# Ordering of the mid-kernel turn's PSUM writes on TensorE against the attention pipeline's use of the same bank

A Trainium2 kernel in raw Bass, reviewed for correctness before it was run.

## The reference

~~~python
import numpy as np
import jax
import jax.numpy as jnp
def _softmax(x, axis=-1):
    return jax.nn.softmax(x, axis=axis)
def _gelu(x):
    return jax.nn.gelu(x, approximate=True)
def _silu(x):
    return jax.nn.silu(x)
def _sigmoid(x):
    return jax.nn.sigmoid(x)
def _layernorm(x, axis=-1, eps=1e-05):
    m = jnp.mean(x, axis=axis, keepdims=True)
    v = jnp.var(x, axis=axis, keepdims=True)
    return (x - m) / jnp.sqrt(v + eps)
def _scatter_add(tgt, idx, src, axis=0):
    return tgt.at[idx].add(src)
def _segment_sum(src, seg, n):
    return jax.ops.segment_sum(src, seg, n)
kernel_name = 'mk_macaron_d1_jaxref_r8_287038'
def setup_inputs(seed: int=0):
    np.random.seed(seed)
    _w = jnp.asarray
    def _L0_attn_setup():
        import jax, jax.numpy as jnp
        import numpy as np
        N_HEADS = 1
        LATENT_DIM = 128
        SCALE = 1.0 / float(np.sqrt(LATENT_DIM * N_HEADS))
        key = jax.random.key(seed)
        kx, kq, ko = jax.random.split(key, 3)
        B, S, D = (4, 512, 128)
        x = jax.random.normal(kx, (B, S, D), dtype=jnp.float32)
        w_qkv = jax.random.normal(kq, (3 * N_HEADS * (LATENT_DIM // N_HEADS), D), dtype=jnp.float32) * 0.02
        w_o = jax.random.normal(ko, (LATENT_DIM, N_HEADS * (LATENT_DIM // N_HEADS)), dtype=jnp.float32) * 0.02
        return {'x': x, 'w_qkv': w_qkv, 'w_o': w_o}
    _L0_attn_in = _L0_attn_setup()
    def _L0_ffn_setup():
        import jax, jax.numpy as jnp
        import numpy as np
        DIM = 128
        DEPTH = 6
        HEADS = 16
        DIM_HEAD = 64
        WINDOW = 32
        INNER = HEADS * DIM_HEAD
        DIM_INNER = int(DIM * 4 * 2 / 3)
        QK_SCALE = 8.0
        def shift_tokens(t):
            a, s = jnp.split(t, 2, -1)
            s = jnp.pad(s, ((0, 0), (1, 0), (0, 0)))[:, :-1]
            return jnp.concatenate([a, s], -1)
        def l2norm(t):
            return t / jnp.maximum(jnp.linalg.norm(t, axis=-1, keepdims=True), 1e-12)
        def rotate_half(x):
            x1, x2 = jnp.split(x, 2, -1)
            return jnp.concatenate([-x2, x1], -1)
        def rotary_tables(n):
            half = jnp.arange(0, DIM_HEAD, 2, dtype=jnp.float32)
            inv_freq = 1.0 / 10000.0 ** (half / DIM_HEAD)
            t = jnp.arange(n, dtype=jnp.float32)
            freqs = t[:, None] * inv_freq[None, :]
            freqs = jnp.concatenate([freqs, freqs], -1)
            base_scale = (half + 0.4 * DIM_HEAD) / (1.4 * DIM_HEAD)
            power = (t - n // 2) / (WINDOW // 2)
            scale = base_scale[None, :] ** power[:, None]
            scale = jnp.concatenate([scale, scale], -1)
            return (freqs, scale)
        def local_attention(q, k, v):
            b, h, n, d = q.shape
            w = WINDOW
            nw = n // w
            bq = q.reshape(b, h, nw, w, d)
            bk = k.reshape(b, h, nw, w, d)
            bv = v.reshape(b, h, nw, w, d)
            def look(t):
                p = jnp.pad(t, ((0, 0), (0, 0), (1, 0), (0, 0), (0, 0)))
                return jnp.concatenate([p[:, :, :nw], p[:, :, 1:]], axis=3)
            bk2, bv2 = (look(bk), look(bv))
            seq = jnp.arange(n).reshape(nw, w)
            seq_p = jnp.pad(seq, ((1, 0), (0, 0)), constant_values=-1)
            jt = jnp.concatenate([seq_p[:nw], seq_p[1:]], axis=1)
            it = seq[:, :, None]
            jb = jt[:, None, :]
            mask = (it < jb) | (it > jb + w) | (jb == -1)
            sim = jnp.einsum('bhwie,bhwje->bhwij', bq, bk2) * QK_SCALE
            sim = jnp.where(mask, -jnp.finfo(sim.dtype).max, sim)
            attn = jax.nn.softmax(sim, -1)
            out = jnp.einsum('bhwij,bhwje->bhwie', attn, bv2)
            return out.reshape(b, h, n, d)
        def attn_layer(x, Wqkv, qs, ksc, Wo):
            b, n, _ = x.shape
            qkv = x @ Wqkv
            q, k, v = jnp.split(qkv, 3, -1)
            sh = lambda t: t.reshape(b, n, HEADS, DIM_HEAD).transpose(0, 2, 1, 3)
            q, k, v = (sh(q), sh(k), sh(v))
            q = l2norm(q) * qs
            k = l2norm(k) * ksc
            freqs, scale = rotary_tables(n)
            cos, sin = (jnp.cos(freqs), jnp.sin(freqs))
            q = q * cos * scale + rotate_half(q) * sin * scale
            inv = 1.0 / scale
            k = k * cos * inv + rotate_half(k) * sin * inv
            out = local_attention(q, k, v)
            out = out.transpose(0, 2, 1, 3).reshape(b, n, INNER)
            return out @ Wo
        def ffn_layer(x, g, bln, W1, b1, W2, b2):
            mu = x.mean(-1, keepdims=True)
            var = ((x - mu) ** 2).mean(-1, keepdims=True)
            xn = (x - mu) / jnp.sqrt(var + 1e-05) * g + bln
            hg = xn @ W1 + b1
            a, gate = jnp.split(hg, 2, -1)
            return a * jax.nn.gelu(gate, approximate=False) @ W2 + b2
        key = jax.random.key(seed)
        ks = jax.random.split(key, 8)
        B, N = (2, 256)
        init = lambda k, shape: jax.random.normal(k, shape, jnp.float32) * 0.02
        return {'x': jax.random.normal(ks[0], (B, N, DIM), jnp.float32), 'Wqkv': init(ks[1], (DEPTH, DIM, 3 * INNER)), 'q_scale': jnp.ones((DEPTH, DIM_HEAD), jnp.float32), 'k_scale': jnp.ones((DEPTH, DIM_HEAD), jnp.float32), 'Wo': init(ks[2], (DEPTH, INNER, DIM)), 'ln_g': jnp.ones((DEPTH, DIM), jnp.float32), 'ln_b': jnp.zeros((DEPTH, DIM), jnp.float32), 'W1': init(ks[3], (DEPTH, DIM, 2 * DIM_INNER)), 'b1': jnp.zeros((DEPTH, 2 * DIM_INNER), jnp.float32), 'W2': init(ks[4], (DEPTH, DIM_INNER, DIM)), 'b2': jnp.zeros((DEPTH, DIM), jnp.float32)}
    _L0_ffn_in = _L0_ffn_setup()
    _d = {'L0_attn_x': _L0_attn_in['x'], 'L0_attn_w_qkv': _L0_attn_in['w_qkv'], 'L0_attn_w_o': _L0_attn_in['w_o'], 'L0_ffn_Wqkv': _L0_ffn_in['Wqkv'], 'L0_ffn_q_scale': _L0_ffn_in['q_scale'], 'L0_ffn_k_scale': _L0_ffn_in['k_scale'], 'L0_ffn_Wo': _L0_ffn_in['Wo'], 'L0_ffn_ln_g': _L0_ffn_in['ln_g'], 'L0_ffn_ln_b': _L0_ffn_in['ln_b'], 'L0_ffn_W1': _L0_ffn_in['W1'], 'L0_ffn_b1': _L0_ffn_in['b1'], 'L0_ffn_W2': _L0_ffn_in['W2'], 'L0_ffn_b2': _L0_ffn_in['b2']}
    _x0 = _d['L0_attn_x']
    _d['L0_attn_x'] = jax.random.normal(jax.random.fold_in(jax.random.key(seed), 1), (4, 512, 128), dtype=_x0.dtype)
    del _x0
    return _d
def reference(L0_attn_x, L0_attn_w_qkv, L0_attn_w_o, L0_ffn_Wqkv, L0_ffn_q_scale, L0_ffn_k_scale, L0_ffn_Wo, L0_ffn_ln_g, L0_ffn_ln_b, L0_ffn_W1, L0_ffn_b1, L0_ffn_W2, L0_ffn_b2):
    def _L0_attn_ref(x, w_qkv, w_o):
        import jax, jax.numpy as jnp
        import numpy as np
        N_HEADS = 1
        LATENT_DIM = 128
        SCALE = 1.0 / float(np.sqrt(LATENT_DIM * N_HEADS))
        B, S, _ = x.shape
        qkv = jnp.einsum('bsd,fd->bsf', x, w_qkv)
        qkv = qkv.reshape(B, S, N_HEADS, 3 * LATENT_DIM).transpose(0, 2, 1, 3)
        q, k, v = jnp.split(qkv, 3, axis=-1)
        attn_logits = jnp.einsum('bhqd,bhkd->bhqk', q, k) * SCALE
        attention = jax.nn.softmax(attn_logits, axis=1)
        values = jnp.einsum('bhqk,bhkd->bhqd', attention, v)
        values = values.transpose(0, 2, 1, 3).reshape(B, S, N_HEADS * LATENT_DIM)
        return jnp.einsum('bsf,of->bso', values, w_o)
    def _L0_ffn_ref(x, Wqkv, q_scale, k_scale, Wo, ln_g, ln_b, W1, b1, W2, b2):
        import jax, jax.numpy as jnp
        import numpy as np
        DIM = 128
        DEPTH = 6
        HEADS = 16
        DIM_HEAD = 64
        WINDOW = 32
        INNER = HEADS * DIM_HEAD
        DIM_INNER = int(DIM * 4 * 2 / 3)
        QK_SCALE = 8.0
        def shift_tokens(t):
            a, s = jnp.split(t, 2, -1)
            s = jnp.pad(s, ((0, 0), (1, 0), (0, 0)))[:, :-1]
            return jnp.concatenate([a, s], -1)
        def l2norm(t):
            return t / jnp.maximum(jnp.linalg.norm(t, axis=-1, keepdims=True), 1e-12)
        def rotate_half(x):
            x1, x2 = jnp.split(x, 2, -1)
            return jnp.concatenate([-x2, x1], -1)
        def rotary_tables(n):
            half = jnp.arange(0, DIM_HEAD, 2, dtype=jnp.float32)
            inv_freq = 1.0 / 10000.0 ** (half / DIM_HEAD)
            t = jnp.arange(n, dtype=jnp.float32)
            freqs = t[:, None] * inv_freq[None, :]
            freqs = jnp.concatenate([freqs, freqs], -1)
            base_scale = (half + 0.4 * DIM_HEAD) / (1.4 * DIM_HEAD)
            power = (t - n // 2) / (WINDOW // 2)
            scale = base_scale[None, :] ** power[:, None]
            scale = jnp.concatenate([scale, scale], -1)
            return (freqs, scale)
        def local_attention(q, k, v):
            b, h, n, d = q.shape
            w = WINDOW
            nw = n // w
            bq = q.reshape(b, h, nw, w, d)
            bk = k.reshape(b, h, nw, w, d)
            bv = v.reshape(b, h, nw, w, d)
            def look(t):
                p = jnp.pad(t, ((0, 0), (0, 0), (1, 0), (0, 0), (0, 0)))
                return jnp.concatenate([p[:, :, :nw], p[:, :, 1:]], axis=3)
            bk2, bv2 = (look(bk), look(bv))
            seq = jnp.arange(n).reshape(nw, w)
            seq_p = jnp.pad(seq, ((1, 0), (0, 0)), constant_values=-1)
            jt = jnp.concatenate([seq_p[:nw], seq_p[1:]], axis=1)
            it = seq[:, :, None]
            jb = jt[:, None, :]
            mask = (it < jb) | (it > jb + w) | (jb == -1)
            sim = jnp.einsum('bhwie,bhwje->bhwij', bq, bk2) * QK_SCALE
            sim = jnp.where(mask, -jnp.finfo(sim.dtype).max, sim)
            attn = jax.nn.softmax(sim, -1)
            out = jnp.einsum('bhwij,bhwje->bhwie', attn, bv2)
            return out.reshape(b, h, n, d)
        def attn_layer(x, Wqkv, qs, ksc, Wo):
            b, n, _ = x.shape
            qkv = x @ Wqkv
            q, k, v = jnp.split(qkv, 3, -1)
            sh = lambda t: t.reshape(b, n, HEADS, DIM_HEAD).transpose(0, 2, 1, 3)
            q, k, v = (sh(q), sh(k), sh(v))
            q = l2norm(q) * qs
            k = l2norm(k) * ksc
            freqs, scale = rotary_tables(n)
            cos, sin = (jnp.cos(freqs), jnp.sin(freqs))
            q = q * cos * scale + rotate_half(q) * sin * scale
            inv = 1.0 / scale
            k = k * cos * inv + rotate_half(k) * sin * inv
            out = local_attention(q, k, v)
            out = out.transpose(0, 2, 1, 3).reshape(b, n, INNER)
            return out @ Wo
        def ffn_layer(x, g, bln, W1, b1, W2, b2):
            mu = x.mean(-1, keepdims=True)
            var = ((x - mu) ** 2).mean(-1, keepdims=True)
            xn = (x - mu) / jnp.sqrt(var + 1e-05) * g + bln
            hg = xn @ W1 + b1
            a, gate = jnp.split(hg, 2, -1)
            return a * jax.nn.gelu(gate, approximate=False) @ W2 + b2
        for i in range(DEPTH):
            x = attn_layer(shift_tokens(x), Wqkv[i], q_scale[i], k_scale[i], Wo[i]) + x
            x = ffn_layer(shift_tokens(x), ln_g[i], ln_b[i], W1[i], b1[i], W2[i], b2[i]) + x
        return x
    x = L0_attn_x
    x = x + 0.5 * _L0_ffn_ref(_layernorm(x, axis=-1), L0_ffn_Wqkv, L0_ffn_q_scale, L0_ffn_k_scale, L0_ffn_Wo, L0_ffn_ln_g, L0_ffn_ln_b, L0_ffn_W1, L0_ffn_b1, L0_ffn_W2, L0_ffn_b2)
    x = x + _L0_attn_ref(_layernorm(x, axis=-1), L0_attn_w_qkv, L0_attn_w_o)
    x = x + 0.5 * _L0_ffn_ref(_layernorm(x, axis=-1), L0_ffn_Wqkv, L0_ffn_q_scale, L0_ffn_k_scale, L0_ffn_Wo, L0_ffn_ln_g, L0_ffn_ln_b, L0_ffn_W1, L0_ffn_b1, L0_ffn_W2, L0_ffn_b2)
    return x
_drawn_inputs = setup_inputs
def setup_inputs(seed=0):
    import zlib
    import numpy as np
    out = dict(_drawn_inputs(seed))
    spreads = {'L0_ffn_q_scale': (1.0, 0.6),
     'L0_ffn_k_scale': (1.0, 0.6),
     'L0_ffn_ln_g': (1.0, 0.6),
     'L0_ffn_ln_b': (0.0, 0.8),
     'L0_ffn_b1': (0.0, 0.415),
     'L0_ffn_b2': (0.0, 0.1)}
    factors = {'L0_ffn_W1': 3.544}
    for name, (base, spread) in spreads.items():
        noise = np.random.default_rng([zlib.crc32(name.encode()), seed]).standard_normal(out[name].shape)
        drawn = base * np.exp(spread * noise) if base else spread * noise
        out[name] = jnp.asarray(drawn.astype(out[name].dtype))
    for name, factor in factors.items():
        out[name] = (out[name] * factor).astype(out[name].dtype)
    return out
~~~

## The kernel before

This version failed with a data race:

~~~text
PsumBankConflict: PSUM bank conflict (core 0): Activation READ(tr1) and the earlier PE WRITE(tr1) both use PSUM bank 1, partitions 0-31, and nothing orders them: the earlier instruction is PE instruction #17407 and engine Activation is only synchronized with PE instructions through #17399. Two engines may not access one 2048-byte PSUM bank within the same 32-partition quadrant at the same time, reads included and whether or not their bytes overlap (here partitions 0-127 on PE and 0-127 on Activation): the bank is one single-ported RAM per partition and the hardware does not arbitrate. On trn2 the NEFF runs to completion and NRT reports TRAINIUM_NC_ERROR_TYPE_PSUM_COLLISION (NRT_EXEC_COMPLETED_WITH_ERR, code 1004), a colliding read can return corrupted data and a colliding Activation or DVE write is mostly dropped; measured for every pairing of a PE write, an Activation read or write and a DVE read or write in one block, clean across quadrants and across banks. Order the two with a semaphore wait, or put them on different banks. (neuron-cc's scheduler fences such pairs, in a pass concourse does not run; Tile serializes the accesses to each PSUM bank.)
Prior Instruction I-55403 :  PE Matmult out=[dt.float32@tr1_set+384:[[512, 128], [1, 128]]] in=[dt.float32@ident_set:[[128, 128], [1, 128]], dt.float32@xwhite_set+384:[[512, 128], [1, 128]]] start_tensor_calc=True stop_tensor_calc=True is_transpose=True tile_size=(128, 128) tile_position=(0, 0)  update:S[xturned]++1
[cut]
~~~

Parts that the change does not touch are left out, as marked.

~~~python
from contextlib import ExitStack
import concourse.bass as bass
import numpy as np
from concourse import mybir
F32 = mybir.dt.float32
BF16 = mybir.dt.bfloat16
F32R = mybir.dt.float32r
ALU = mybir.AluOpType
ACT = mybir.ActivationFunctionType
AX_X = mybir.AxisListType.X
P = 128
SEQS, SEQ = 4, 512
TPS = SEQ // P
DEPTH = 6
PASSES = 2
HEADS, DH = 16, 64
INNER = HEADS * DH
HALF = INNER // 2
UH = HEADS // 2
PAIRS = UH // 2
WIN = 32
WPT = P // WIN
KEYS = 2 * WIN
HID = int(P * 4 * 2 / 3)
CHUNKS = [(c, min(P, HID - c)) for c in range(0, HID, P)]
NCH = len(CHUNKS)
UPS = 2 * TPS
UPL = UPS * SEQS
LAYERS = PASSES * DEPTH
UNITS = UPL * LAYERS
SEQ_LAYERS = SEQS * LAYERS
MID, LAST = SEQS * (DEPTH - 1), SEQS * (LAYERS - 1)
QK_SCALE = 8.0
SQUARE_SCALE = 256.0
SQUARE_FLOOR = 1e-24 * SQUARE_SCALE ** 2
EPS = 1e-5
MASKED = -1e30
ONE, DMA_ONE = 1, 16
BLOCKS = 6
HS = SEQ // 2
TURN_AT, STATS_AT, WHITE_AT, BACK_AT, NORM_AT, GATED_AT, DOWN_AT, ADD_AT = 3, 4, 5, 6, 7, 8, 9, 10
LOAD_AT, HIGH_AT, LOW_AT = 2, 5, 8
HALF_AT, STATS1_AT, SUM_AT, MIX_AT, MIXED_AT, STATS2_AT, OUT_AT, BACK2_AT = 10, 11, 12, 13, 14, 14, 15, 16
TAIL = UPS + 4
BLOCK_ORDER = (0, 2, 4, 1, 3, 5)
# ... lines 46 to 70 left out
def build(nc, x, w_qkv, w_o, Wqkv, Wo, W1, W2, scales_dram, vecs_dram, rot_dram, mask_dram, ident_dram, out):
    ctx = ExitStack()
    with ctx:
        def sb(name, shape, dt=F32):
            return ctx.enter_context(nc.sbuf_tensor(name, shape, dt))
        def sem(name):
            return ctx.enter_context(nc.semaphore(name))
# ... lines 78 to 147 left out
        tr0, tr1 = (ctx.enter_context(nc.psum_tensor(n, [P, 512], F32)) for n in ("tr0", "tr1"))
        s_ps, of_ps, qk_ps = (ctx.enter_context(nc.psum_tensor(n, [P, 2, 512], F32)) for n in ("s_ps", "of_ps", "qk_ps"))
# ... lines 150 to 199 left out
        ptp_ready = sem("ptp_ready")
        pt_ready = sem("pt_ready")
        vn_ready = sem("vn_ready")
        vhead_in = [sem(f"vhead_in{h}") for h in range(2)]
# ... lines 204 to 465 left out
        def _(act):
            for released in (sq_ready, qt_ready, kt_ready, prob_ready, pt_ready, vn_ready, ot_ready, fd_ready, ftok_ready,
                             fn_hi_ready, gate_ready, guess_ready, mask_ready):
                act.sem_inc(released, ONE)
# ... lines 470 to 527 left out
            def weights_out(U):
                act.wait_ge(ptp_ready, ONE + U + 1)
                act.wait_ge(o_ready, ONE + max(0, U - 1))
                nc.scalar.activation(pt[U % 2][:, :, :].rearrange("p a n -> p (a n)"), tr1[:, :], ACT.Copy).then_inc(pt_ready, 1)
            def outputs(U):
                act.wait_ge(o_ready, ONE + U + 1)
# ... lines 534 to 819 left out
        def _(pe):
# ... lines 821 to 836 left out
            def token_sum(n, s):
                k = SEQS + 2 * s
                pe.wait_ge(pt_ready, ONE + n)
                pe.wait_ge(xshift_ready, k + 1)
                pe.wait_ge(zeros_ready, 5)
# ... lines 842 to 846 left out
            def mix(n, s):
                pe.wait_ge(pt_ready, ONE + n)
                pe.wait_ge(hsum_ready, s + 1)
                pe.wait_ge(mixt_ready, 1)
# ... lines 851 to 857 left out
                nc.tensor.matmul(dst, hi, wqkv_lo[g % 2][:, cols], start=False, stop=False)
                return nc.tensor.matmul(dst, lo, wqkv_hi[g % 2][:, cols], start=False, stop=True)
            def project_qk(U):
                pe.wait_ge(rot_parts, ONE + U)
                if U % UPS == 0:
                    pe.wait_ge(xs_split, ONE + U // UPS + 1)
                if U % UPL < 2:
                    pe.wait_ge(wqkv_split, BLOCKS * (U // UPL) + 3 * (U % UPL) + 2)
                project(qk_ps[:, 0, :], U, 0)
                project(qk_ps[:, 1, :], U, 1).then_inc(qk_ready, 1)
            def project_v(U):
                pe.wait_ge(qt_ready, ONE + U + 1)
                if U % UPL < 2:
                    pe.wait_ge(wqkv_split, BLOCKS * (U // UPL) + 3 * (U % UPL) + 3)
                project(tr0[:, :], U, 2).then_inc(v_ready, 1)
            def query_heads(U):
                h = U % 2
                pe.wait_ge(qkn_ready, ONE + U + 1)
                if live(U - 3):
                    pe.wait_ge(y_added, ONE + U - 2)
                else:
                    pe.wait_ge(vn_ready, ONE + U)
                    pe.wait_ge(mac_ready, SEQS)
                if (it := ffn_of(U - 1, GATED_AT)) is not None:
                    pe.wait_ge(hid_ready, ONE + 2 * NCH * it + 6)
                for a in range(PAIRS):
                    last = nc.tensor.transpose(tr0[:, a * P:(a + 1) * P],
                                               rot_c[h][:, 0, 2 * a:2 * a + 2, :].rearrange("p h d -> p (h d)"), ident[:, :])
                last.then_inc(qtp_ready, 1)
            def key_heads(U):
                h = U % 2
                if live(U - 2):
                    pe.wait_ge(pt_ready, ONE + U - 1)
                else:
                    pe.wait_ge(kt_ready, ONE + U)
                if (it := ffn_of(U - 1, GATED_AT)) is not None:
                    pe.wait_ge(hid_ready, ONE + 2 * NCH * (it + 1))
                if (s := mid_of(U, SUM_AT + 1)) is not None:
                    pe.wait_ge(hsum_ready, s + 1)
                if (s := mid_of(U, MIXED_AT)) is not None:
                    pe.wait_ge(mix_added, s + 1)
                if (s := mid_of(U, BACK2_AT)) is not None:
                    pe.wait_ge(mac_ready, SEQS + s + 1)
                for a in range(PAIRS):
                    last = nc.tensor.transpose(tr1[:, a * P:(a + 1) * P],
                                               rot_c[h][:, 1, 2 * a:2 * a + 2, :].rearrange("p h d -> p (h d)"), ident[:, :])
                last.then_inc(ktp_ready, 1)
            def scores(U):
                h, t = U % 2, U // 2 % TPS
                if U == 0:
                    pe.wait_ge(mask_in, 16)
                    for hp in range(2):
                        nc.tensor.matmul(s_ps[:, hp, 0:PAIRS * KEYS], ident16[:, :],
                                         mask[:, 0, :].unsqueeze(1).to_broadcast([P, 2, 2 * KEYS]),
                                         start=True, stop=False, skip_group_check=True)
                else:
                    pe.wait_ge(mask_ready, ONE + U)
                pe.wait_ge(kt_ready, ONE + U + 1)
                for a1 in range(2):
                    for gg in range(2):
                        for ws in range(2):
                            for a0 in range(2):
                                for hp in range(2):
                                    a, w, c = 2 * a1 + a0, 2 * gg + ws, 2 * ws + a0
                                    rows = slice(hp * DH, (hp + 1) * DH)
                                    at = t * P + w * WIN
                                    last = nc.tensor.matmul(
                                        s_ps[c * WIN:(c + 1) * WIN, hp, (2 * a1 + gg) * KEYS:(2 * a1 + gg + 1) * KEYS],
                                        qt[h][rows, a, w * WIN:(w + 1) * WIN], kt[h][rows, a, at:at + KEYS],
                                        start=False, stop=True, skip_group_check=True)
                last.then_inc(s_ready, 1)
            def prob_major(U):
                pe.wait_ge(probn_ready, ONE + U + 1)
                if live(U + 1):
                    pe.wait_ge(kt_ready, ONE + U + 2)
                else:
                    pe.wait_ge(pt_ready, ONE + U)
                for a in range(PAIRS):
                    last = nc.tensor.transpose(tr1[:, a * P:(a + 1) * P],
                                               prob[U % 2][:, 2 * a:2 * a + 2, :].rearrange("p g k -> p (g k)"), ident[:, :])
                last.then_inc(ptp_ready, 1)
            def weigh_values(U):
                TG, h, n = U // 2, U % 2, U + 2
                if (it := ffn_of(n, STATS_AT)) is not None:
                    pe.wait_ge(fstat_ready, it + 1)
                if (it := ffn_of(n, WHITE_AT + 1)) is not None:
                    pe.wait_ge(ftok_ready, ONE + it + 1)
                if (it := ffn_of(n, NORM_AT + 1)) is not None:
                    pe.wait_ge(fd_ready, ONE + it + 1)
                if (j := half_of(n, HALF_AT + 1)) is not None:
                    pe.wait_ge(half_added, j + 1)
                if n == 5:
                    pe.wait_ge(tw_out, 1)
                if n == 7:
                    pe.wait_ge(mixt_ready, 1)
                if (it := ffn_of(n, GATED_AT + 1)) is not None:
                    pe.wait_ge(hid_ready, ONE + 2 * NCH * (it + 1))
                if (it := ffn_of(n, ADD_AT)) is not None:
                    pe.wait_ge(xa_ready, ONE + it + 1)
                pe.wait_ge(pt_ready, ONE + U + 1)
                pe.wait_ge(vs_in[h], TG * 16 + 16 + DMA_ONE)
                pe.wait_ge(vhead_in[h], TG * 16 + 16)
                pe.wait_ge(ot_ready, ONE + U)
                for a in range(PAIRS):
                    for ws in range(2):
                        for hp in range(2):
                            for gg in range(2):
                                c, rows = 2 * ws + a % 2, slice(gg * KEYS, (gg + 1) * KEYS)
                                at = a * KEYS + ws * WIN
                                last = nc.tensor.matmul(
                                    o_ps[hp * DH:(hp + 1) * DH, gg, at:at + WIN], (vn if ws else vs)[h][rows, 2 * a + hp, :],
                                    pt[h][rows, 2 * hp + a // 2, c * WIN:(c + 1) * WIN], start=True, stop=True, skip_group_check=True)
                last.then_inc(o_ready, 1)
            def project_out(U):
                h, g = U % 2, U // UPL
                pe.wait_ge(ot_ready, ONE + U + 1)
                if live(U + 2):
                    pe.wait_ge(vn_ready, ONE + U + 3)
                else:
                    pe.wait_ge(y_added, ONE + U)
                if U % UPL == 0:
                    pe.wait_ge(wo_in, 16 * (g + 1))
                for a in range(PAIRS):
                    last = nc.tensor.matmul(tr0[:, 0:P], wo[g % 2][:, h, a, :], ot[h][:, :, a, :],
                                            start=a == 0, stop=a == PAIRS - 1)
                last.then_inc(y_ready, 1)
            def token_major(it):
                pe.wait_ge(fs_in, 32 * it + 32)
                pe.wait_ge(xa_ready, ONE + it)
                for c in range(TPS):
                    last = nc.tensor.transpose(f_ps[:, c // 2, c % 2 * P:(c % 2 + 1) * P], fs[:, c * P:(c + 1) * P], ident[:, :])
                last.then_inc(ftr_ready, 1)
            def feature_major(it):
                pe.wait_ge(ftok_ready, ONE + it + 1)
                for c in range(TPS):
                    last = nc.tensor.transpose(f_ps[:, c // 2, c % 2 * P:(c % 2 + 1) * P], ftok[:, c, :], ident[:, :])
                last.then_inc(fback_ready, 1)
            def gated(n, it):
                pe.wait_ge(fn_split, ONE + it + 1)
                pe.wait_ge(w1_split, ONE + it // SEQS + 1)
                for i in range(2 * NCH):
                    c, m = CHUNKS[i // 2]
                    half = slice((i % 2) * HS, (i % 2 + 1) * HS)
                    if i == 1:
                        pe.wait_ge(pt_ready, ONE + min(n, UNITS))
                    if i == 2:
                        pe.wait_ge(y_added, ONE + min(n - 1, UNITS))
                    if i >= 3:
                        pe.wait_ge(hid_ready, ONE + 2 * NCH * it + i - 2)
                    for part in range(2):
                        dst = (gated_gate if part else gated_up)[i % 3][0:m, :]
                        cols = slice(part * HID + c, part * HID + c + m)
                        nc.tensor.matmul(dst, w1_hi[:, cols], fn_hi[:, half], start=True, stop=False)
                        nc.tensor.matmul(dst, w1_hi[:, cols], fn_lo[:, half], start=False, stop=False)
                        last = nc.tensor.matmul(dst, w1_lo[:, cols], fn_hi[:, half], start=False, stop=True)
                    last.then_inc(gated_ps, 1)
            def down(n, it):
                pe.wait_ge(ot_ready, ONE + min(n - 1, UNITS))
                pe.wait_ge(w2_in, 16 * NCH * (it // SEQS + 1))
                pe.wait_ge(hid_ready, ONE + 2 * NCH * (it + 1))
                for j, (c, m) in enumerate(CHUNKS):
                    for i in range(2):
                        last = nc.tensor.matmul(f_ps[:, i, :], w2[0:m, j, :], hid[j][0:m, i * HS:(i + 1) * HS],
                                                start=j == 0, stop=j == NCH - 1)
                last.then_inc(fy_ready, 1)
            for s in range(SEQS):
                turn(s, start_ps[s])
            for n in slots:
                after_gated = (it := ffn_of(n - 1, GATED_AT)) is not None
                if after_gated and not live(n):
                    pe.wait_ge(hid_ready, ONE + 2 * NCH * (it + 1))
                if live(n + 2):
                    project_qk(n + 2)
                if live(n):
                    query_heads(n)
                    key_heads(n)
                if live(n - 2):
                    weigh_values(n - 2)
                if live(n):
                    project_v(n)
                    scores(n)
                if (it := ffn_of(n, DOWN_AT)) is not None:
                    down(n, it)
                if live(n - 1):
                    prob_major(n - 1)
                if live(n - 2):
                    project_out(n - 2)
                if (it := ffn_of(n, TURN_AT)) is not None:
                    token_major(it)
                if (it := ffn_of(n, BACK_AT)) is not None:
                    feature_major(it)
                if (it := ffn_of(n, GATED_AT)) is not None:
                    gated(n, it)
                if (j := half_of(n, HALF_AT)) is not None:
                    half_turn(j)
                if (s := mid_of(n, SUM_AT)) is not None:
                    token_sum(n, s)
                if (s := mid_of(n, MIX_AT)) is not None:
                    mix(n, s)
                if (s := mid_of(n, OUT_AT)) is not None:
                    turn(SEQS + s, tr1[:, :])
                if n == 3:
                    pe.wait_ge(mid_w_in, 32)
                    nc.tensor.transpose(f_ps[:, 0, 0:P], wo_rows[:, :], ident[:, :]).then_inc(tw_ready, 1)
                if n == 5:
                    pe.wait_ge(tw_out, 1)
                    nc.tensor.matmul(f_ps[:, 0, 0:P], wqkv_rows[:, :], woT[:, :], start=True, stop=True).then_inc(mixt_ps, 1)
def layer_vectors(ln_g, ln_b, b1, b2):
    out = np.zeros((P, DEPTH, 3 + 2 * NCH), np.float32)
    for i, v in enumerate((ln_g, ln_b, b2)):
        out[:, :, i] = v.T
    for part in range(2):
        for j, (c, n) in enumerate(CHUNKS):
            out[0:n, :, 3 + part * NCH + j] = b1[:, part * HID + c:part * HID + c + n].T
    return out
def wo_rows_by_pair(w):
    return w.reshape(DEPTH, HEADS // 2, P, P).transpose(0, 2, 1, 3).reshape(DEPTH, P, -1)
def kernel(**inputs):
    import ml_dtypes
    from concourse import bacc
    from concourse.bass_utils import run_bass_kernel_spmd
    given = {name.removeprefix("L0_"): np.asarray(a) for name, a in inputs.items()}
    x = given["attn_x"]
    nc = bacc.Bacc("TRN2", target_bir_lowering=False, num_devices=1)
    arrays = {
        "x_dram": x.reshape(-1, P),
        "w_qkv_dram": given["attn_w_qkv"],
        "w_o_dram": given["attn_w_o"],
        "layer_wqkv_dram": given["ffn_Wqkv"],
        "layer_wo_dram": wo_rows_by_pair(given["ffn_Wo"]),
        "layer_w1_dram": given["ffn_W1"],
        "layer_w2_dram": given["ffn_W2"],
        "layer_scales_dram": np.stack([given["ffn_q_scale"], given["ffn_k_scale"]], 1),
        "layer_vectors_dram": layer_vectors(*(given["ffn_" + n] for n in ("ln_g", "ln_b", "b1", "b2"))),
        "rotary_base_dram": rotary_base().reshape(P, -1),
        "score_mask_dram": score_mask().astype(ml_dtypes.bfloat16),
        "identity_dram": np.eye(P, dtype=np.float32),
    }
    arrays = {name: np.ascontiguousarray(a) for name, a in arrays.items()}
    args = [nc.dram_tensor(name, a.shape, mybir.dt.from_np(a.dtype), kind="ExternalInput").ap()
            for name, a in arrays.items()]
    out = nc.dram_tensor("out", (SEQS * SEQ, P), F32, kind="ExternalOutput").ap()
    build(nc, *args, out)
    r = run_bass_kernel_spmd(nc, [arrays], core_ids=[0])
    return r.results[0]["out"].reshape(x.shape)
~~~

## The change

Between the two FFN passes, each sequence's attention output is whitened and turned back to feature-major form by four PE transposes into `tr1`. That bank also carries key heads and transposed attention weights in every slot. The change makes PE wait for ScalarE to finish copying the current slot's attention weights out of `tr1` before the turn overwrites it. `token_sum` and `mix` already use the same wait for their own use of the bank.

~~~diff
--- before.py
+++ after.py
@@ -1054,8 +1054,9 @@
                     token_sum(n, s)
                 if (s := mid_of(n, MIX_AT)) is not None:
                     mix(n, s)
                 if (s := mid_of(n, OUT_AT)) is not None:
+                    pe.wait_ge(pt_ready, ONE + n)
                     turn(SEQS + s, tr1[:, :])
                 if n == 3:
                     pe.wait_ge(mid_w_in, 32)
                     nc.tensor.transpose(f_ps[:, 0, 0:P], wo_rows[:, :], ident[:, :]).then_inc(tw_ready, 1)
~~~

## The check

The check is the build for the chip, then a run in the instruction-level simulator with its race detector on. The run must end, and the outputs must be finite and agree with the reference within bounds. The ways it can end:

A. it passes
B. a data race: two accesses to the same memory (SBUF, PSUM or DRAM) that nothing orders, a PSUM bank conflict among them
C. a semaphore race: a wait that different increments can meet, or an increment or clear that is not ordered with a wait and can change what the wait sees
D. deadlock or hang: instructions wait on each other for ever, whether the build finds the cycle, the simulator stops, or the run times out
E. NaN or inf turns up in an output or on the way
F. wrong values: finite, but they differ from the reference by more than the check allows
G. a read of memory that was never written or still holds another tile's data, or an access out of bounds
H. the build refuses the kernel: no space, an operand or instruction that the hardware rules do not allow, or a check of the builder such as low-precision accumulation
I. the chip stops the program with an error

## The review, before the run

**The reported conflict.** PE order in slot n is `key_heads(n)`, `weigh_values(n-2)`, `project_v(n)`, `scores(n)`, `prob_major(n-1)`, `project_out(n-2)`, then `turn(SEQS + s, tr1[:, :])`. ScalarE was ordered only through PE #17399, and the offending write is #17407. The eight instructions between fit `project_out`'s four matmuls and the turn's four transposes, the last of which reads `xwhite` at offset 384. So #17399 is the last transpose of `prob_major(n-1)`, and the ScalarE read is `weights_out(n-1)`. `project_out` waits on `ot_ready` and `vn_ready`, and neither covers that read.

**Does the new wait cover it?** `pt_ready` starts at ONE. `weights_out(U)` adds 1 on the activation that reads `tr1`, so `weights_out(n-1)` brings it to ONE + n. The wait is `pe.wait_ge(pt_ready, ONE + n)`, which is exact.

Taking `MID` = 20 and an offset of one sequence, the first such slot is about 20·8 + 8 + 15 = 183. That needs 184, reached by `weights_out(182)`. The later ones are at about 191, 199 and 207. All lie far below UNITS = 384, so the producing unit exists and no `min` is needed.

**Semaphore race.** The shown increments of `pt_ready` are the opening `sem_inc` and the activation's increment, both on ScalarE. The semaphore only rises, and `key_heads`, `prob_major` and `gated` already wait on it. Safe.

**Deadlock.** PE now stalls until ScalarE reaches `weights_out(n-1)`. That needs `ptp_ready` from `prob_major(n-1)` and `o_ready >= ONE + n - 2`, which `weigh_values(n-3)` supplied in the previous slot. Both come before the turn in PE order.

ScalarE might still wait, directly or through another engine, for the turn before that copy. The detector's message rules this out: at the read, ScalarE was synchronised only through #17399. The wait adds no cycle at s = 0, and the shown structure repeats for s = 1 to 3.

**Other users of `tr1` around the turn.**
- Key heads of slot n: `prob_major(n-1)` waits `kt_ready >= ONE + n + 1`, so they have been read. Safe.
- Next PE write after the turn: `key_heads(n+1)` at `BACK2_AT` = 16 waits `mac_ready >= SEQS + s + 1`, one step per turn. The turn's reader should be finished by then.
- `token_sum` (12) and `mix` (13): each has the `pt_ready` wait, and the next slot's `key_heads` waits `hsum_ready` or `mix_added`. Safe.
- `gated` can fall in slot n+1. It waits `pt_ready >= ONE + min(n, UNITS)` at i = 1, and PE has already passed the `mac_ready` wait in that slot's `key_heads`. Safe.

**Other banks.** The turn writes only `tr1`. `tr0`, `of_ps`, `s_ps` and `qk_ps` keep their waits, and the earlier run exercised them up to roughly slot 183 without a report. `down` waits `ot_ready >= ONE + min(n-1, UNITS)`, so the output accumulators have been drained before it.

**Values and shapes.** No operand, dtype or arithmetic changes. Transposes overwrite, so old `tr1` contents do not leak into the turn. Previously the turn could overwrite attention weights before they were copied, and that is now excluded.

**Least trusted place.** It is the path just after the turn: the unshown reader that raises `mac_ready`, and its position in its own engine's slot n+1. If that reader stood behind a wait on `ktp_ready` of the same unit, `key_heads(n+1)` would hang. The analogous `hsum_ready` and `mix_added` handshakes completed for s = 0, which supports the pattern. The second pass and final output were not reached by the failing run, so another race or a wrong value there remains possible. Pass two reuses the schedule of pass one, and the drain waits shown are clamped to UNITS.

Chances: A 0.73, B 0.12, C 0.02, D 0.05, E 0.01, F 0.05, G 0.01, H 0.005, I 0.005.

Forecast: A.

## The result

The version failed with a data race.

~~~text
PsumBankConflict: PSUM bank conflict (core 0): PE WRITE(of_ps) and the earlier DVE READ(of_ps) both use PSUM bank 4, partitions 0-31, and nothing orders them: the earlier instruction is DVE instruction #4915 and engine PE is only synchronized with DVE instructions through #4914. Two engines may not access one 2048-byte PSUM bank within the same 32-partition quadrant at the same time, reads included and whether or not their bytes overlap (here partitions 0-127 on DVE and 0-127 on PE): the bank is one single-ported RAM per partition and the hardware does not arbitrate. On trn2 the NEFF runs to completion and NRT reports TRAINIUM_NC_ERROR_TYPE_PSUM_COLLISION (NRT_EXEC_COMPLETED_WITH_ERR, code 1004), a colliding read can return corrupted data and a colliding Activation or DVE write is mostly dropped; measured for every pairing of a PE write, an Activation read or write and a DVE read or write in one block, clean across quadrants and across banks. Order the two with a semaphore wait, or put them on different banks. (neuron-cc's scheduler fences such pairs, in a pass concourse does not run; Tile serializes the accesses to each PSUM bank.)
Prior Instruction I-34699 : DVE TensorScalarPtr wait:S[half_ps]>=7 out=[dt.float32@x0_set+1024:[[2048, 128], [1, 512]]] in=[dt.float32@of_ps_set+256:[[1024, 128], [512, 2], [1, 256]], 0.5, dt.float32@x0_set+1024:[[2048, 128], [1, 512]]] op0=AluOpType.mult reverse0=False op1=AluOpType.add reverse1=False apply_transpose=False is_tensor_scalar_addr=False is_scalar_tensor_tensor=True is_tensor_tensor_scan=False negate_second_output=False  update:S[half_added]++1
Current Instruction I-78250 :  PE Matmult wait:S[xa_ready]>=48 out=[dt.float32@of_ps_set+256:[[1024, 128], [1, 128]]] in=[dt.float32@ident_set:[[128, 128], [1, 128]], dt.float32@fs_set:[[512, 128], [1, 128]]] start_tensor_calc=True stop_tensor_calc=True is_transpose=True tile_size=(128, 128) tile_position=(0, 0) 
~~~

## The repair

A later version passed the same check. Against the failing version:

~~~diff
--- before.py
+++ after.py
@@ -1037,18 +1037,20 @@
                     project_v(n)
                     scores(n)
                 if (it := ffn_of(n, DOWN_AT)) is not None:
                     down(n, it)
                 if live(n - 1):
                     prob_major(n - 1)
                 if live(n - 2):
                     project_out(n - 2)
                 if (it := ffn_of(n, TURN_AT)) is not None:
+                    if (j := half_of(n, HALF_AT + 1)) is not None:
+                        pe.wait_ge(half_added, j + 1)
                     token_major(it)
                 if (it := ffn_of(n, BACK_AT)) is not None:
                     feature_major(it)
                 if (it := ffn_of(n, GATED_AT)) is not None:
                     gated(n, it)
                 if (j := half_of(n, HALF_AT)) is not None:
                     half_turn(j)
                 if (s := mid_of(n, SUM_AT)) is not None:
                     token_sum(n, s)
~~~

## Why

**The instruction pair.** The PE write waits `S[xa_ready]>=48` and transposes `fs` into `of_ps_set+256`. In `token_major` the wait is `pe.wait_ge(xa_ready, ONE + it)`, so `it` = 47. That is the last FFN iteration, since `SEQ_LAYERS` = 4 × 12 = 48. The write is the first transpose, `c` = 0, into `f_ps[:, 0, 0:P]`. `f_ps` must therefore be a part of `of_ps`, although its definition is left out.

The DVE read waits `S[half_ps]>=7`, adds half of `of_ps` columns that include those 128 into `x0_set+1024`, and raises `half_added`. Offset 1024 is the third block of 512, sequence 2. With one `half_ps` increment per half turn this is `j` = 6, the half turn of iteration 46.

**Why they meet.** `HALF_AT + 1` = 11 and `UPS + TURN_AT` = 8 + 3 = 11. The slot after one iteration's half turn is thus the slot in which the next iteration's `token_major` writes the same columns.

The only shown PE wait on `half_added` is in `weigh_values`: `if (j := half_of(n, HALF_AT + 1)) is not None:` then `pe.wait_ge(half_added, j + 1)`. That call stands under `if live(n - 2):`. While units last, `weigh_values(n - 2)` precedes `token_major` in the slot, and `token_major` borrows its wait.

**Where it stops holding.** `UNITS` = 8 × 4 × 12 = 384. Iteration 47's last unit is 383, and `project_out` handles it in slot 385. Counting FFN slots from `UPS * (it + 1)`, which is inferred because `ffn_of` is left out, `token_major(47)` falls in slot 387. There `n - 2` = 385 is past the last unit, so `weigh_values` and its wait are skipped.

On the same count, `token_major` for iterations 45 and 46 falls in slots 371 and 379. There `n - 2` is 369 and 377, both still live. The half turn of iteration 47 has no `token_major` after it. The first pass's half turns come long before the drain. By this count only `j` = 6 is exposed to a later `token_major`.

The two waits left in `token_major` do not help. `fs_in` counts arrivals of `fs`. `xa_ready` at 48 did not cover the read, since the tool finds PE synchronised with DVE only through #4914 while the read is #4915.

**Relation to the reviewed change.** The added `pe.wait_ge(pt_ready, ONE + n)` has nothing to do with this fault. PE is now in the second pass's last `token_major`, which is after all the between-pass turns in program order, and the earlier `tr1` report is absent. The `of_ps` gap is in unchanged code, and the earlier run stopped before reaching it.

**The repair.** It puts the same test and `pe.wait_ge(half_added, j + 1)` directly before `token_major(it)`. For `j` = 6 the wait needs 7, the value the DVE read itself raises, so the write follows the read. In live slots the wait repeats the one already passed.

It is a cure and not a silencer. Write and read share bytes, so without the wait the transpose could replace half-turn data before DVE adds it. The repaired version passed the whole check, so the wait caused no deadlock there and the check found no later fault.

**Not settled.** The bodies of `half_turn`, `half_of`, `ffn_of` and `live` are left out. The exact slot number rests on inference. The missing wait itself rests on the message and the passing repair.

## On a chip

Yes, it could do harm. The Trainium skill's page "PSUM — Partial Sum Buffer" says a TensorE write meeting a VectorE read in one bank and quadrant raises a collision error and the read mostly returns wrong data; by the code a write that landed first would also replace bytes DVE has yet to read, which could spoil the final sum even without an exact overlap. Whether the two would meet in time on a real run, given the `fs_in` wait, is not shown.

## The review in hindsight

The review's account of the edit held. The `pt_ready` count was exact, and the run went on past the between-pass turns to `it` = 47.

The step that went wrong was the dismissal of other banks: "`of_ps`, `s_ps` and `qk_ps` keep their waits, and the earlier run exercised them up to roughly slot 183 without a report." That covers less than half of the slots and none of the drain. The gap was then played down with "Pass two reuses the schedule of pass one, and the drain waits shown are clamped to UNITS." That does not hold for every wait shown.

Some waits are clamped, such as those in `gated` and `down`. The wait on `half_added` is not clamped. It sits inside `weigh_values`, which disappears when `live(n - 2)` fails.

`token_major` shows only the `fs_in` and `xa_ready` waits. `HALF_AT + 1` equals `UPS + TURN_AT`, and on the inferred slot count the last `token_major` falls after the last live `weigh_values`. Those shown lines were enough to ask what orders the last `token_major` after the preceding half turn. The body of `half_turn` was left out, so its use of `f_ps` had to be guessed.

The review did say that the second pass was not reached and that another race was possible, and gave B 0.12.

## What to carry to other kernels

In a software-pipelined kernel, list for each PSUM write the waits that stand in its own function and those it borrows from a neighbour earlier in the slot. Then check the drain slots, where the neighbour's liveness test fails and the borrowed wait goes with it. When a race repair moves the first failure, the earlier run says nothing about slots after its stop, so trace the remaining phases, the last iteration above all.
